# A change to a kernel

A Trainium2 kernel in raw Bass. Each change is traced through the code before it is run; then its result is given, and at the end why.

## The inputs

From the reference program:

~~~python
kernel_name = 'mk_xattn_ffn_d1_seqx_r8_2b48e6'
~~~

The reference program's inputs, by name, type and shape:

~~~text
x: float32 [4, 256, 256]
itok_BxS_13_99985: int32 [4, 256]
ctx_2048: float32 [4, 256, 256]
L0_ffn_gate_w: float32 [8, 256]
L0_ffn_expert_fc1: float32 [8, 176, 256]
L0_ffn_expert_fc2: float32 [8, 176, 256]
L0_ffn_expert_proj: float32 [8, 256, 176]
L0_ffn_shared_fc1: float32 [704, 256]
L0_ffn_shared_fc2: float32 [704, 256]
L0_ffn_shared_proj: float32 [256, 704]
L0_ffn_shared_gate_w: float32 [1, 256]
~~~

## The kernel

This version passes the check below.

~~~python
from contextlib import ExitStack
import concourse.bass as bass
from concourse import mybir
ALU = mybir.AluOpType
ACT = mybir.ActivationFunctionType
AX = mybir.AxisListType
F32 = mybir.dt.float32
F32R = mybir.dt.float32r
BF16 = mybir.dt.bfloat16
I32 = mybir.dt.int32
U32 = mybir.dt.uint32
P = 128
D = 256
KD = D // P
TOK = 1024
NT = TOK // P
HALF = 512
TH = HALF // P
E1 = 4
F1 = 256
VOCAB = 12500
E2 = 8
F2 = 176
FS = 704
NJ1 = E1 * F1 // P
NJS = -(-FS // P)
WT = 3 * D
NB = F2 // 2
WU = KD * 2 * F2
WD = 2 * D
WX = WU + WD
NX = 2 * TOK // P + E2 - 1
ROW = D + 2
OOB = 4096.0
GW = 16
NG = 10
EPS = 1e-5
LAG = {"u1": 3, "us": 2}
RING = max(LAG.values()) + 1
NSTAGE = 3
CH = 4
LOADS = [(c, min(CH, NX - c)) for c in range(0, NX, CH)]
def schedule():
    h1 = [("u1", 0, j) for j in range(NJ1)], [("u1", 1, j) for j in range(NJ1)]
    sh = [("us", 0, j) for j in range(NJS)], [("us", 1, j) for j in range(NJS)]
    return ([("t", 0, 0), ("t", 1, 0)] + h1[0] + h1[1][:6] + [("t", 0, 0)] + h1[1][6:] + sh[0][:1] + [("r", 0, 0)]
            + sh[0][1:4] + [("t", 1, 0)] + sh[0][4:5] + [("r", 1, 0)] + sh[0][5:] + sh[1][:1] + [("p", 0, 0)]
            + sh[1][1:])
STEPS = schedule()
UNITS = [i for i, s in enumerate(STEPS) if s[0][0] == "u"]
T_STEPS = [i for i, s in enumerate(STEPS) if s[0] == "t"]
def ends_group(u):
    kind, _, j = STEPS[UNITS[u]]
    return j % (F1 // P) == F1 // P - 1 if kind == "u1" else j == NJS - 1
GROUP_END = [u for u in range(len(UNITS)) if ends_group(u)]
NG1 = 2 * E1
def downs():
    after, u, lag = [], 0, 0
    for i, (kind, _, _) in enumerate(STEPS):
        lag = LAG.get(kind, lag)
        end = len(UNITS) if i == len(STEPS) - 1 else sum(s + lag <= i for s in UNITS)
        after.append(list(range(u, max(u, end))))
        u = max(u, end)
    return after
DOWNS = downs()
def group_of(u):
    return sum(ends_group(v) for v in range(u))
def first_of_group(u):
    return u == 0 or ends_group(u - 1)
def t_index(i):
    return sum(s[0] == "t" for s in STEPS[:i])
NSTG = E1 + NJS + E2
FIRST = 2
SPLIT_UNITS = [0, 2, 3, 5, 6, 8, 9, 11, 12, 14, 16, 17, 18, 19, 20, 21]
SPLITS = {UNITS[u]: FIRST + k for k, u in enumerate(SPLIT_UNITS)}
NORM_STEP = {n: next(i for i, d in enumerate(DOWNS) if GROUP_END[E1 * (n - 1) - 1] in d) for n in (2, 3)}
def program(nc, x, ids, ctx_t, ws, wx, gate, out):
    with ExitStack() as ctx:
        def sb(name, shape, dt):
            return ctx.enter_context(nc.sbuf_tensor(name, shape, dt))
        def sem(name):
            return ctx.enter_context(nc.semaphore(name))
        w_hi = sb("w_hi", [P, E2 * WX], F32R)
        w_lo = sb("w_lo", [P, E2 * WX], F32R)
        W1 = E1 * KD * F1
        w1_hi, w1_lo = [w[:, E2 * WX - W1:].rearrange("p (e k f) -> p e k f", e=E1, k=KD) for w in (w_hi, w_lo)]
        wx_hi, wx_lo = [w[:].rearrange("p (e c) -> p e c", e=E2) for w in (w_hi, w_lo)]
        ws_hi = sb("ws_hi", [P, NJS, WT], F32R)
        ws_lo = sb("ws_lo", [P, NJS, WT], F32R)
        g_raw = sb("g_raw", [P, KD, NG], F32)
        g_hi = sb("g_hi", [P, KD, NG], F32R)
        g_lo = sb("g_lo", [P, KD, NG], F32R)
        stage = sb("stage", [P, NSTAGE, WX], F32)
        xs = sb("xs", [P, NT, D], F32)
        xn = sb("xn", [P, NT, ROW], F32)
        xt_hi = sb("xt_hi", [P, KD, TOK], F32R)
        xt_lo = sb("xt_lo", [P, KD, TOK], F32R)
        idt = sb("idt", [P, NT], I32)
        eid = sb("eid", [P, NT], F32)
        mask = sb("mask", [P, E1, NT], F32)
        work = sb("work", [P, 4, HALF], F32)
        sg = work[:, 0:2]
        hf = work[:, 2:4]
        h_hi = sb("h_hi", [P, RING, HALF], F32R)
        h_lo = sb("h_lo", [P, RING, HALF], F32R)
        xr = sb("xr", [P, 2, CH, ROW], F32)
        xp_hi, xp_lo = [a[:, :, 0:D].rearrange("p r (k n) -> p r k n", k=KD) for a in (h_hi, h_lo)]
        hp_hi, hp_lo = [a[0:NB, :, D:2 * D].rearrange("p r (b n) -> p r b n", b=2) for a in (h_hi, h_lo)]
        sp_ = sb("sp_", [P, 2, F2], F32)
        hp = sb("hp", [P, 2, F2], F32)
        yp = sb("yp", [P, 3, D], F32)
        fill = sb("fill", [P, ROW], F32)
        ident = sb("ident", [P, P], F32)
        iota8 = sb("iota8", [P, E2], F32)
        iota_j = sb("iota_j", [P, NX, E2], F32)
        upper = sb("upper", [P, P], BF16)
        ones = sb("ones", [P, P], BF16)
        ones8 = sb("ones8", [P, E2], F32)
        half_neg = sb("half_neg", [P, TH], F32)
        st = sb("st", [P, NT, 6], F32)
        mv = sb("mv", [P, NT, 2], F32)
        ve = sb("ve", [P, NT], F32)
        rstd = sb("rstd", [P, NT], F32)
        mx = sb("mx", [P, NT], F32)
        logit = sb("logit", [P, NT, NG], F32)
        lg = sb("lg", [P, NT, E2], F32)
        ee = sb("ee", [P, NT, E2], F32)
        eg = sb("eg", [P, NT], F32)
        gs = sb("gs", [P, NT], F32)
        es = sb("es", [P, NT], F32)
        m8 = sb("m8", [P, NT, 8], F32)
        i8 = sb("i8", [P, NT, 8], U32)
        i8f = sb("i8f", [P, NT, 8], F32)
        prob = sb("prob", [P, NT, 2], F32)
        first = sb("first", [P, NT], F32)
        second = sb("second", [P, NT], F32)
        wt = sb("wt", [P, NT, 2], F32)
        tmp = sb("tmp", [P, NT, 2], F32)
        oh = sb("oh", [P, 2, NT, E2], F32)
        chosen = sb("chosen", [P, NT, E2], BF16)
        n_i = sb("n_i", [P, E2], I32)
        n_t = sb("n_t", [P, E2], F32)
        end_t = sb("end_t", [P, E2], F32)
        start = sb("start", [P, E2], F32)
        place_e = sb("place_e", [P, NT, E2], F32)
        place_f = sb("place_f", [P, 2, NT], F32)
        place = sb("place", [P, 2, NT], I32)
        past = sb("past", [P, NX, E2], F32)
        te = sb("te", [P, NX], F32)
        te2 = sb("te2", [P, NX], F32)
        te_i = sb("te_i", [P, NX], I32)
        row = sb("row", [P, NX], I32)
        slot = [[ctx.enter_context(nc.psum_tensor(f"slot{i}_{b}", [P, HALF], F32)) for b in range(3)]
                for i in range(2)]
        yb = [ctx.enter_context(nc.psum_tensor(f"y{b}", [P, 2, D], F32)) for b in range(TH // 2)]
        ybanks = [yb, [slot[i][2][:].rearrange("p (t d) -> p t d", t=2) for i in range(2)]]
        rows_in = nc.dram_tensor("rows_in", (NX * P, ROW), F32).ap()
        rows_out = nc.dram_tensor("rows_out", (2 * TOK, D), F32).ap()
        x_in = [sem(f"x_in{q}") for q in range(NT // 2)]
        g_in = sem("g_in")
        ids_in = sem("ids_in")
        stage_in = [sem(f"stage_in{i}") for i in range(NSTAGE)]
        consts = sem("consts")
        fill_ok = sem("fill_ok")
        filled = sem("filled")
        lo_ok = sem("lo_ok")
        whi_ok = sem("whi_ok")
        ghi_ok = sem("ghi_ok")
        g_ok = sem("g_ok")
        ve_ok = sem("ve_ok")
        rstd_ok = sem("rstd_ok")
        xn_ok = sem("xn_ok")
        z_ok = sem("z_ok")
        drained = sem("drained")
        thi_ok = sem("thi_ok")
        silu_ok = sem("silu_ok")
        hhi_ok = sem("hhi_ok")
        hlo_ok = sem("hlo_ok")
        down_ok = sem("down_ok")
        y_free = sem("y_free")
        lg_ok = sem("lg_ok")
        exp_ok = sem("exp_ok")
        chosen_ok = sem("chosen_ok")
        place_ok = sem("place_ok")
        tiles_ok = sem("tiles_ok")
        sent = sem("sent")
        rows_ok = [sem(f"rows_ok{i}") for i in range(2)]
        xt_ok = sem("xt_ok")
        xhi_ok = sem("xhi_ok")
        xlo_ok = sem("xlo_ok")
        up_ok = sem("up_ok")
        sp_ok = sem("sp_ok")
        hp_ok = sem("hp_ok")
        ht_ok = sem("ht_ok")
        hphi_ok = sem("hphi_ok")
        hplo_ok = sem("hplo_ok")
        yd_ok = sem("yd_ok")
        yp_ok = sem("yp_ok")
        row_ok = sem("row_ok")
        back = [sem(f"back{i}") for i in range(3)]
        pair_in = [sem(f"pair_in{i}") for i in range(3)]
        chain = sem("chain")
        out_ok = sem("out_ok")
        stored = sem("stored")
        xf = x.rearrange("(t p) d -> p t d", p=P)
        of = out.rearrange("(t p) d -> p t d", p=P)
        LATE = NSTG - -(-W1 // WX)
        def stage_views(n):
            raw = stage[:, n % NSTAGE]
            if n < E1:
                raw = raw[:, 0:KD * F1].rearrange("p (k f) -> p k f", k=KD)
                return ctx_t[:, n], raw, w1_hi[:, n], w1_lo[:, n]
            if n < E1 + NJS:
                j = n - E1
                return ws[j], raw[:, 0:WT], ws_hi[:, j], ws_lo[:, j]
            e = n - E1 - NJS
            return wx[e], raw, wx_hi[:, e], wx_lo[:, e]
        def pair_buf(q):
            return stage[:, q % 3, 0:4 * D].rearrange("p (t c) -> p t c", t=2)
        def split_done(eng, n):
            eng.wait_ge(lo_ok, n + 1)
        block = ctx.enter_context(nc.Block())
        @block.sync
        def _(sp):
            for q in range(NT // 2):
                sp.dma_start(xs[:, 2 * q:2 * q + 2], xf[:, 2 * q:2 * q + 2]).then_inc(x_in[q], 16)
            for n in range(NSTG):
                if n >= NSTAGE:
                    split_done(sp, n - NSTAGE)
                src, dst, _, _ = stage_views(n)
                sp.dma_start(dst, src).then_inc(stage_in[n % NSTAGE], 16)
                if n == 0:
                    sp.dma_start(idt[:], ids).then_inc(ids_in, 16)
                if n == 1:
                    sp.dma_start(g_raw[:], gate).then_inc(g_in, 16)
                if n == 3:
                    sp.wait_ge(fill_ok, 2)
                    sp.dma_start(rows_in.rearrange("(j p) c -> p j c", p=P),
                                 fill[:].unsqueeze(1).broadcast_to([P, NX, ROW])).then_inc(filled, 16)
            sp.wait_ge(sent, 16 * 2 * NT)
            for c, (j0, nj) in enumerate(LOADS):
                if c >= 2:
                    sp.wait_ge(xt_ok, LOADS[c - 1][0])
                    sp.wait_ge(row_ok, LOADS[c - 1][0])
                sp.dma_start(xr[:, c % 2, 0:nj], rows_in.rearrange("(j p) c -> p j c", p=P)[:, j0:j0 + nj])\
                    .then_inc(rows_ok[c % 2], 16)
            for i in range(3):
                sp.wait_ge(back[i], 16 * len(range(i, NX, 3)))
            pairs = rows_out.rearrange("(t p k) d -> p t (k d)", p=P, k=2)
            for q in range(NT // 2):
                if q >= 3:
                    sp.wait_ge(out_ok, 2 * (q - 2))
                sp.dma_start(pair_buf(q), pairs[:, 2 * q:2 * q + 2]).then_inc(pair_in[q % 3], 16)
            for q in range(NT // 2):
                sp.wait_ge(out_ok, 2 * q + 2)
                sp.dma_start(of[:, 2 * q:2 * q + 2], xs[:, 2 * q:2 * q + 2]).then_inc(stored, 16)
            sp.wait_ge(stored, 16 * NT // 2)
        @block.gpsimd
        def _(pool):
            nc.gpsimd.memset(half_neg[:], -0.5)
            nc.gpsimd.memset(ident[:], 0.0)
            nc.gpsimd.memset(ones8[:], 1.0)
            nc.gpsimd.memset(ones[:], 1.0)
            nc.gpsimd.memset(upper[:], 1.0)
            nc.gpsimd.memset(fill[:, 0:D], 0.0).then_inc(fill_ok, 1)
            nc.gpsimd.memset(fill[:, D:ROW], OOB).then_inc(fill_ok, 1)
            nc.gpsimd.iota(iota8[:], pattern=[[1, E2]], base=0, channel_multiplier=0,
                           allow_small_or_imprecise_dtypes=True)
            nc.gpsimd.iota(iota_j[:], pattern=[[1, NX], [0, E2]], base=0, channel_multiplier=0,
                           allow_small_or_imprecise_dtypes=True)
            nc.gpsimd.iota(xn[:, :, D], pattern=[[2 * P, NT]], base=0, channel_multiplier=2,
                           allow_small_or_imprecise_dtypes=True).then_inc(consts, 1)
            pool.wait_ge(consts, 1)
            nc.gpsimd.affine_select(out=ident[:], in_=ident[:], compare_op=ALU.not_equal, fill=1.0,
                                    base=0, pattern=[[-1, P]], channel_multiplier=1)
            nc.gpsimd.affine_select(out=upper[:], in_=upper[:], compare_op=ALU.is_gt, fill=0.0, base=0,
                                    pattern=[[1, P]], channel_multiplier=-1).then_inc(consts, 1)
            def rstds(n):
                t = TH * (n % 2)
                pool.wait_ge(ve_ok, n + 1)
                nc.gpsimd.tensor_tensor(rstd[:, t:t + TH], ve[:, t:t + TH], half_neg[:],
                                        ALU.pow).then_inc(rstd_ok, 1)
            def split_lo(n):
                _, raw, hi, lo = stage_views(n)
                pool.wait_ge(whi_ok, n + 1)
                nc.gpsimd.tensor_tensor(lo, raw, hi.bitcast(F32), ALU.subtract).then_inc(lo_ok, 1)
            rstds(0)
            rstds(1)
            for n in range(FIRST):
                split_lo(n)
            for i in range(len(STEPS)):
                for n in (2, 3):
                    if i == NORM_STEP[n]:
                        rstds(n)
                if i in SPLITS:
                    split_lo(SPLITS[i])
            pool.wait_ge(place_ok, 1)
            pool.wait_ge(filled, 16)
            for t in range(NT):
                for k in range(2):
                    nc.gpsimd.indirect_dma_start(
                        out=rows_in, out_offset=bass.IndirectOffsetOnAxis(ap=place[:, k, t:t + 1].bitcast(U32), axis=0),
                        in_=xn[:, t], in_offset=None).then_inc(sent, 16)
            for j in range(NX):
                pool.wait_ge(yp_ok, j + 1)
                pool.wait_ge(row_ok, j + 1)
                nc.gpsimd.indirect_dma_start(
                    out=rows_out, out_offset=bass.IndirectOffsetOnAxis(ap=row[:, j:j + 1].bitcast(U32), axis=0),
                    in_=yp[:, j % 3], in_offset=None, bounds_check=2 * TOK - 1, oob_is_err=False)\
                    .then_inc(back[j % 3], 16)
        @block.scalar
        def _(act):
            def split_hi(n):
                _, raw, hi, _ = stage_views(n)
                if n == LATE:
                    act.wait_ge(down_ok, 2 * NJ1)
                act.wait_ge(stage_in[n % NSTAGE], 16 * (n // NSTAGE + 1))
                nc.scalar.copy(hi, raw).then_inc(whi_ok, 1)
            split_hi(0)
            u = 0
            pending = []
            def split_h(v):
                act.wait_ge(drained, UNITS[v] + 1)
                if v >= RING:
                    act.wait_ge(down_ok, v - RING + 1)
                nc.scalar.copy(h_hi[:, v % RING], hf[:, v % 2]).then_inc(hhi_ok, 1)
            for i, (kind, h, j) in enumerate(STEPS):
                s = slot[i % 2]
                act.wait_ge(z_ok, i + 1)
                if kind == "t":
                    n = t_index(i)
                    cols = slice(h * HALF, (h + 1) * HALF)
                    for k in range(KD):
                        nc.scalar.copy(xt_hi[:, k, cols], s[k][:]).then_inc(thi_ok, 1)
                    if n == 0:
                        split_hi(1)
                elif kind == "r":
                    if h:
                        act.wait_ge(lg_ok, 1)
                        nc.scalar.activation(ee[:], lg[:], ACT.Exp).then_inc(exp_ok, 1)
                        nc.scalar.activation(eg[:], logit[:, :, E2], ACT.Exp, scale=-1.0).then_inc(exp_ok, 1)
                elif kind == "p":
                    pass
                else:
                    if u >= 2:
                        act.wait_ge(drained, UNITS[u - 2] + 1)
                    nc.scalar.activation(sg[:, u % 2], s[0][:], ACT.Silu).then_inc(silu_ok, 1)
                    pending.append(u)
                    u += 1
                if len(pending) > 1 or (pending and kind in "trp"):
                    split_h(pending.pop(0))
                if i in SPLITS:
                    split_hi(SPLITS[i])
                if i == 1:
                    act.wait_ge(g_in, 16)
                    nc.scalar.copy(g_hi[:], g_raw[:]).then_inc(ghi_ok, 1)
            for v in pending:
                split_h(v)
            def rows_hi(j):
                act.wait_ge(xt_ok, j + 1)
                if j >= 3:
                    act.wait_ge(up_ok, j - 2)
                nc.scalar.copy(xp_hi[:, j % 3], slot[j % 2][0][:, 0:D].rearrange("p (k n) -> p k n", k=KD))\
                    .then_inc(xhi_ok, 1)
            def gate_silu(j):
                act.wait_ge(up_ok, j + 1)
                if j >= 2:
                    act.wait_ge(hp_ok, j - 1)
                nc.scalar.activation(sp_[:, j % 2], slot[j % 2][1][:, 0:F2], ACT.Silu).then_inc(sp_ok, 1)
            def hidden_hi(j):
                act.wait_ge(ht_ok, j + 1)
                if j >= 3:
                    act.wait_ge(yd_ok, j - 2)
                nc.scalar.copy(hp_hi[:, j % 3], slot[j % 2][2][0:NB, 0:D].rearrange("p (b n) -> p b n", b=2))\
                    .then_inc(hphi_ok, 1)
            act.wait_ge(down_ok, len(UNITS))
            rows_hi(0)
            rows_hi(1)
            for j in range(NX + 1):
                if j < NX:
                    gate_silu(j)
                if j + 2 < NX:
                    rows_hi(j + 2)
                if j:
                    hidden_hi(j - 1)
        @block.vector
        def _(dve):
            links = [0]
            def link(ins):
                links[0] += 1
                ins.then_inc(chain, 1)
                dve.wait_ge(chain, links[0])
            def statistics(n):
                t0 = TH * (n % 2)
                for t in range(t0, t0 + TH):
                    if n < 2 and t % 2 == 0:
                        dve.wait_ge(x_in[t // 2], 16)
                    last = nc.vector.bn_stats(st[:, t], xs[:, t])
                link(last)
                for t in range(t0, t0 + TH):
                    last = nc.vector.bn_aggr(mv[:, t], st[:, t])
                link(last)
                nc.vector.tensor_scalar(ve[:, t0:t0 + TH], mv[:, t0:t0 + TH, 1], EPS, None,
                                        ALU.add).then_inc(ve_ok, 1)
            def normalize(n):
                dve.wait_ge(rstd_ok, n + 1)
                if n >= 2:
                    dve.wait_ge(z_ok, T_STEPS[n - 2] + 1)
                for t in range(TH * (n % 2), TH * (n % 2) + TH):
                    nc.vector.tensor_scalar(xn[:, t, 0:D], xs[:, t], mv[:, t, 0:1], rstd[:, t:t + 1],
                                            ALU.subtract, ALU.mult).then_inc(xn_ok, 1)
            def masks():
                dve.wait_ge(ids_in, 16)
                link(nc.vector.tensor_scalar(eid[:], idt[:], float(VOCAB // E1), None, ALU.is_ge))
                for k in (2, 3):
                    link(nc.vector.scalar_tensor_tensor(eid[:], idt[:], float(k * (VOCAB // E1)), eid[:],
                                                        ALU.is_ge, ALU.add))
                for e in range(E1):
                    last = nc.vector.tensor_scalar(mask[:, e], eid[:], float(e), None, ALU.is_equal)
                link(last)
            def split_h(v):
                dve.wait_ge(hhi_ok, v + 1)
                nc.vector.tensor_tensor(h_lo[:, v % RING], hf[:, v % 2], h_hi[:, v % RING].bitcast(F32),
                                        ALU.subtract).then_inc(hlo_ok, 1)
            def drain_y(g, h):
                dve.wait_ge(down_ok, GROUP_END[g] + 1)
                if g:
                    dve.wait_ge(y_free, g)
                for t in range(TH):
                    n = h * TH + t
                    y = ybanks[g % 2][t // 2][:, t % 2]
                    weight = mask[:, g % E1, n:n + 1] if g < NG1 else gs[:, n:n + 1]
                    ins = nc.vector.scalar_tensor_tensor(xs[:, n], y, weight, xs[:, n], ALU.mult, ALU.add)
                ins.then_inc(y_free, 1)
            statistics(0)
            normalize(0)
            statistics(1)
            normalize(1)
            masks()
            u = 0
            pending = []
            for i, (kind, h, j) in enumerate(STEPS):
                s = slot[i % 2]
                dve.wait_ge(z_ok, i + 1)
                if kind == "t":
                    n = t_index(i)
                    cols = slice(h * HALF, (h + 1) * HALF)
                    for k in range(KD):
                        dve.wait_ge(thi_ok, KD * n + k + 1)
                        last = nc.vector.tensor_tensor(xt_lo[:, k, cols], s[k][:],
                                                       xt_hi[:, k, cols].bitcast(F32), ALU.subtract)
                    last.then_inc(drained, 1)
                    if n == 1:
                        dve.wait_ge(ghi_ok, 1)
                        nc.vector.tensor_tensor(g_lo[:], g_raw[:], g_hi[:].bitcast(F32),
                                                ALU.subtract).then_inc(g_ok, 1)
                elif kind == "r":
                    nc.vector.tensor_copy(logit[:, h * TH:(h + 1) * TH],
                                          s[0][:, 0:TH * GW].rearrange("p (t g) -> p t g", g=GW)[:, :, 0:NG])\
                        .then_inc(drained, 1)
                if kind == "r" and h:
                    dve.wait_ge(drained, i + 1)
                    link(nc.vector.tensor_reduce(mx[:], logit[:, :, 0:E2], AX.X, ALU.max))
                    nc.vector.tensor_tensor(lg[:], logit[:, :, 0:E2],
                                            mx[:].unsqueeze(2).broadcast_to([P, NT, E2]),
                                            ALU.subtract).then_inc(lg_ok, 1)
                    dve.wait_ge(exp_ok, 2)
                    link(nc.vector.tensor_scalar(gs[:], eg[:], 1.0, None, ALU.add))
                    link(nc.vector.reciprocal(gs[:], gs[:]))
                    link(nc.vector.tensor_reduce(es[:], ee[:], AX.X, ALU.add))
                    link(nc.vector.reciprocal(es[:], es[:]))
                    for t in range(NT):
                        last = nc.vector.max(m8[:, t], ee[:, t])
                    link(last)
                    for t in range(NT):
                        last = nc.vector.max_index(i8[:, t], m8[:, t], ee[:, t])
                    link(last)
                    link(nc.vector.tensor_copy(i8f[:], i8[:]))
                    for k in range(2):
                        last = nc.vector.tensor_tensor(oh[:, k], iota8[:].unsqueeze(1).broadcast_to([P, NT, E2]),
                                                       i8f[:, :, k:k + 1].broadcast_to([P, NT, E2]), ALU.is_equal)
                    link(last)
                    nc.vector.tensor_tensor(chosen[:], oh[:, 0], oh[:, 1], ALU.add).then_inc(chosen_ok, 1)
                    nc.vector.tensor_tensor(xn[:, :, D + 1], i8f[:, :, 0], i8f[:, :, 1], ALU.add)
                    nc.vector.tensor_tensor(prob[:], m8[:, :, 0:2], es[:].unsqueeze(2).broadcast_to([P, NT, 2]), ALU.mult)
                    link(nc.vector.tensor_tensor(first[:], i8f[:, :, 0], i8f[:, :, 1], ALU.is_lt))
                    link(nc.vector.tensor_scalar(second[:], first[:], -1.0, 1.0, ALU.mult, ALU.add))
                    for k in range(2):
                        nc.vector.tensor_tensor(wt[:, :, k], prob[:, :, k], first[:], ALU.mult)
                        last = nc.vector.tensor_tensor(tmp[:, :, k], prob[:, :, 1 - k], second[:], ALU.mult)
                    link(last)
                    link(nc.vector.tensor_tensor(wt[:], wt[:], tmp[:], ALU.add))
                elif kind == "p":
                    count = s[1][:, 0:E2]
                    link(nc.vector.tensor_scalar(n_i[:], count, float(P - 1), None, ALU.add))
                    link(nc.vector.tensor_scalar(n_i[:], n_i[:], P.bit_length() - 1, None, ALU.arith_shift_right))
                    link(nc.vector.tensor_copy(n_t[:], n_i[:]))
                    link(nc.vector.tensor_tensor_scan(end_t[:], ones8[:], n_t[:], 0.0, ALU.mult, ALU.add))
                    link(nc.vector.tensor_tensor(start[:], end_t[:], n_t[:], ALU.subtract))
                    link(nc.vector.tensor_scalar(start[:], start[:], float(P), None, ALU.mult))
                    nc.vector.tensor_tensor(place_e[:], s[0][:, 0:NT * E2].rearrange("p (t e) -> p t e", e=E2),
                                            start[:].unsqueeze(1).broadcast_to([P, NT, E2]),
                                            ALU.add).then_inc(drained, 1)
                    dve.wait_ge(drained, i + 1)
                    for k in range(2):
                        last = nc.vector.tensor_tensor(oh[:, k], oh[:, k], place_e[:], ALU.mult)
                    link(last)
                    link(nc.vector.tensor_reduce(place_f[:], oh[:], AX.X, ALU.add))
                    nc.vector.tensor_copy(place[:], place_f[:]).then_inc(place_ok, 1)
                    link(nc.vector.tensor_tensor(past[:], end_t[:].unsqueeze(1).broadcast_to([P, NX, E2]), iota_j[:],
                                                 ALU.is_le))
                    link(nc.vector.tensor_reduce(te[:], past[:], AX.X, ALU.add))
                    link(nc.vector.tensor_scalar(te[:], te[:], float(E2 - 1), None, ALU.min))
                    nc.vector.tensor_scalar(te2[:], te[:], 2.0, None, ALU.mult)
                    nc.vector.tensor_copy(te_i[:], te[:]).then_inc(tiles_ok, 1)
                    dve.wait_ge(tiles_ok, 1)
                elif kind[0] == "u":
                    dve.wait_ge(silu_ok, u + 1)
                    b = s[0] if kind == "u1" else s[1]
                    if u >= 2:
                        dve.wait_ge(hlo_ok, u - 1)
                    nc.vector.tensor_tensor(hf[:, u % 2], sg[:, u % 2], b[:],
                                            ALU.mult).then_inc(drained, 1)
                    pending.append(u)
                    u += 1
                if len(pending) > 1 or (pending and kind in "trp"):
                    split_h(pending.pop(0))
                for n in (2, 3):
                    if i == NORM_STEP[n] + 1:
                        normalize(n)
                for g, end in enumerate(GROUP_END):
                    if end in DOWNS[i] and i < len(STEPS) - 1:
                        drain_y(g, STEPS[UNITS[end]][1])
                        if g in (E1 - 1, NG1 - 1):
                            dve.wait_ge(y_free, g + 1)
                            statistics(2 + g // E1)
            for v in pending:
                split_h(v)
            drain_y(NG1 + 1, 1)
            def rows_lo(j):
                dve.wait_ge(xhi_ok, j + 1)
                nc.vector.tensor_tensor(xp_lo[:, j % 3], slot[j % 2][0][:, 0:D].rearrange("p (k n) -> p k n", k=KD),
                                        xp_hi[:, j % 3].bitcast(F32), ALU.subtract).then_inc(xlo_ok, 1)
            def row_numbers(j):
                c = j // CH
                dve.wait_ge(rows_ok[c % 2], 16 * (c // 2 + 1))
                tail = xr[:, c % 2, j % CH, D:ROW]
                nc.vector.scalar_tensor_tensor(row[:, j:j + 1], tail[:, 1:2], te2[:, j:j + 1], tail[:, 0:1],
                                               ALU.is_lt, ALU.add).then_inc(row_ok, 1)
            def hidden(j):
                dve.wait_ge(sp_ok, j + 1)
                if j >= 2:
                    dve.wait_ge(ht_ok, j - 1)
                nc.vector.tensor_tensor(hp[:, j % 2], sp_[:, j % 2], slot[j % 2][1][:, F2:2 * F2],
                                        ALU.mult).then_inc(hp_ok, 1)
            def hidden_lo(j):
                dve.wait_ge(hphi_ok, j + 1)
                nc.vector.tensor_tensor(hp_lo[:, j % 3], slot[j % 2][2][0:NB, 0:D].rearrange("p (b n) -> p b n", b=2),
                                        hp_hi[:, j % 3].bitcast(F32), ALU.subtract).then_inc(hplo_ok, 1)
            def result(j):
                dve.wait_ge(yd_ok, j + 1)
                if j >= 3:
                    dve.wait_ge(back[j % 3], 16 * (j // 3))
                nc.vector.tensor_copy(yp[:, j % 3], yb[j % 2][:, 0]).then_inc(yp_ok, 1)
            rows_lo(0)
            rows_lo(1)
            for j in range(NX + 2):
                if j < NX:
                    row_numbers(j)
                    hidden(j)
                if j + 2 < NX:
                    rows_lo(j + 2)
                if 1 <= j <= NX:
                    hidden_lo(j - 1)
                if j >= 2:
                    result(j - 2)
            for t in range(NT):
                q = t // 2
                dve.wait_ge(pair_in[q % 3], 16 * (q // 3 + 1))
                pair = pair_buf(q)[:, t % 2].rearrange("p (k d) -> p k d", k=2)
                link(nc.vector.scalar_tensor_tensor(xs[:, t], pair[:, 0], wt[:, t, 0:1], xs[:, t], ALU.mult, ALU.add))
                nc.vector.scalar_tensor_tensor(xs[:, t], pair[:, 1], wt[:, t, 1:2], xs[:, t], ALU.mult,
                                               ALU.add).then_inc(out_ok, 1)
        @block.tensor
        def _(pe):
            def three(ps, lhs, rhs, start, stop):
                (lh, ll), (rh, rl) = lhs, rhs
                nc.tensor.matmul(ps, lh, rh, start=start, stop=False, skip_group_check=True)
                nc.tensor.matmul(ps, lh, rl, start=False, stop=False, skip_group_check=True)
                return nc.tensor.matmul(ps, ll, rh, start=False, stop=stop, skip_group_check=True)
            def down(u):
                kind, h, j = STEPS[UNITS[u]]
                pe.wait_ge(hlo_ok, u + 1)
                g = group_of(u)
                if first_of_group(u) and g >= 2:
                    pe.wait_ge(y_free, g - 1)
                for t in range(TH):
                    cols = slice(t * P, t * P + P)
                    if kind == "u1":
                        w = [a[:, j * P // F1, j % KD, :] for a in (w1_hi, w1_lo)]
                    else:
                        w = [a[:, j, 2 * D:3 * D] for a in (ws_hi, ws_lo)]
                    last = three(ybanks[g % 2][t // 2][:, t % 2], [a[:, u % RING, cols] for a in (h_hi, h_lo)], w,
                                 first_of_group(u) and t % 2 == 0, ends_group(u))
                last.then_inc(down_ok, 1)
            for i, (kind, h, j) in enumerate(STEPS):
                s = slot[i % 2]
                if i >= 2:
                    pe.wait_ge(drained, i - 1)
                cols = slice(h * HALF, (h + 1) * HALF)
                if kind == "t":
                    n = t_index(i)
                    pe.wait_ge(xn_ok, TH * (n + 1))
                    pe.wait_ge(consts, 2)
                    for k in range(KD):
                        for t in range(TH):
                            last = nc.tensor.transpose(s[k][:, t * P:t * P + P], xn[:, h * TH + t, k * P:k * P + P],
                                                       ident[:])
                elif kind == "r":
                    pe.wait_ge(drained, T_STEPS[2 + h] + 1)
                    pe.wait_ge(g_ok, 1)
                    for t in range(TH):
                        at = h * HALF + t * P
                        for k in range(KD):
                            last = three(s[0][:, t * GW:t * GW + NG],
                                         [a[:, k, at:at + P] for a in (xt_hi, xt_lo)],
                                         [a[:, k, :] for a in (g_hi, g_lo)], k == 0, k == KD - 1)
                elif kind == "p":
                    pe.wait_ge(chosen_ok, 1)
                    flat = chosen[:].rearrange("p t e -> p (t e)")
                    nc.tensor.matmul(s[0][:, 0:NT * E2], upper[:], flat, start=True, stop=False, skip_group_check=True)
                    for d in range(1, NT):
                        nc.tensor.matmul(s[0][:, d * E2:NT * E2], ones[:], flat[:, 0:(NT - d) * E2],
                                         start=False, stop=d == NT - 1, skip_group_check=True)
                    for t in range(NT):
                        last = nc.tensor.matmul(s[1][:, 0:E2], ones[:], chosen[:, t], start=t == 0, stop=t == NT - 1)
                else:
                    if kind == "u1":
                        pe.wait_ge(drained, T_STEPS[h] + 1)
                        split_done(pe, j * P // F1)
                        tiles = [(0, [[a[:, j * P // F1, k, (j % 2) * P:(j % 2) * P + P] for a in (w1_hi, w1_lo)]
                                      for k in range(KD)])]
                    else:
                        pe.wait_ge(drained, T_STEPS[2 + h] + 1)
                        split_done(pe, E1 + j)
                        tiles = [(b, [[a[:, j, b * D + k * P:b * D + k * P + P] for a in (ws_hi, ws_lo)]
                                      for k in range(KD)]) for b in range(2)]
                    for b, w in tiles:
                        for k in range(KD):
                            last = three(s[b][:], w[k], [a[:, k, cols] for a in (xt_hi, xt_lo)],
                                         k == 0, k == KD - 1)
                last.then_inc(z_ok, 1)
                for u in DOWNS[i]:
                    down(u)
            def rows_t(j):
                c = j // CH
                pe.wait_ge(rows_ok[c % 2], 16 * (c // 2 + 1))
                if j < 2:
                    pe.wait_ge(drained, len(STEPS) - j % 2)
                else:
                    pe.wait_ge(xlo_ok, j - 1)
                for k in range(KD):
                    last = nc.tensor.transpose(slot[j % 2][0][:, k * P:k * P + P],
                                               xr[:, c % 2, j % CH, k * P:k * P + P], ident[:])
                last.then_inc(xt_ok, 1)
            def up(j, e):
                pe.wait_ge(xlo_ok, j + 1)
                if j >= 2:
                    pe.wait_ge(hp_ok, j - 1)
                for k in range(KD):
                    w = [a[:, bass.ds(e * WX + k * 2 * F2, 2 * F2)] for a in (w_hi, w_lo)]
                    last = three(slot[j % 2][1][:, 0:2 * F2], [a[:, j % 3, k] for a in (xp_hi, xp_lo)], w,
                                 k == 0, k == KD - 1)
                last.then_inc(up_ok, 1)
            def hidden_t(j):
                pe.wait_ge(hp_ok, j + 1)
                if j >= 2:
                    pe.wait_ge(hplo_ok, j - 1)
                else:
                    pe.wait_ge(y_free, NG1 + 2)
                for b in range(2):
                    last = nc.tensor.transpose(slot[j % 2][2][0:NB, b * P:b * P + P], hp[:, j % 2, b * NB:(b + 1) * NB],
                                               ident[:])
                last.then_inc(ht_ok, 1)
            def down_x(j, e):
                pe.wait_ge(hplo_ok, j + 1)
                if j >= 2:
                    pe.wait_ge(yp_ok, j - 1)
                else:
                    pe.wait_ge(y_free, NG1 + 2)
                for b in range(2):
                    w = [a[0:NB, bass.ds(e * WX + WU + b * D, D)] for a in (w_hi, w_lo)]
                    last = three(yb[j % 2][:, 0], [a[:, j % 3, b] for a in (hp_hi, hp_lo)], w, b == 0, b == 1)
                last.then_inc(yd_ok, 1)
            rows_t(0)
            rows_t(1)
            pe.wait_ge(tiles_ok, 1)
            split_done(pe, NSTG - 1)
            regs = [pe.alloc_register(f"expert{j}") for j in range(NX)]
            nc.tensor.load(regs, te_i[0:1, 0:NX])
            expert = {}
            for j in range(NX + 2):
                if j < NX:
                    expert[j] = nc.tensor.snap(regs[j], min_val=0, max_val=E2 - 1)
                    up(j, expert[j])
                if j + 2 < NX:
                    rows_t(j + 2)
                if 1 <= j <= NX:
                    hidden_t(j - 1)
                if j >= 2:
                    down_x(j - 2, expert[j - 2])
def kernel(**inputs):
    import numpy as np
    import concourse.bacc as bacc
    from concourse import mybir as mb
    from concourse.bass_utils import run_bass_kernel_spmd
    x = np.ascontiguousarray(inputs["x"]).reshape(TOK, D)
    ids = np.ascontiguousarray(inputs["itok_BxS_13_99985"]).reshape(TOK)
    ctx_t = np.ascontiguousarray(np.asarray(inputs["ctx_2048"]).reshape(E1, F1, KD, P).transpose(3, 0, 2, 1))
    def blocks(a):
        a = a.reshape(*a.shape[:-1], KD, P)
        return np.moveaxis(a, -3, -1).swapaxes(-3, -2)
    def padded(a):
        return np.concatenate([a, np.zeros((NJS * P - FS, D), np.float32)]).reshape(NJS, P, D)
    ws = np.zeros((NJS, P, WT), np.float32)
    for b, name in enumerate(("shared_fc1", "shared_fc2")):
        ws[:, :, b * D:(b + 1) * D] = blocks(padded(np.asarray(inputs["L0_ffn_" + name]))).reshape(NJS, P, D)
    ws[:, :, 2 * D:] = padded(np.asarray(inputs["L0_ffn_shared_proj"]).T)
    wx = np.zeros((E2, P, WX), np.float32)
    up = wx[:, :, :WU].reshape(E2, P, KD, 2, F2)
    for b, name in enumerate(("expert_fc1", "expert_fc2")):
        up[:, :, :, b] = blocks(np.asarray(inputs["L0_ffn_" + name]))
    wx[:, :, :WU] = up.reshape(E2, P, WU)
    proj = np.asarray(inputs["L0_ffn_expert_proj"]).reshape(E2, D, 2, NB)
    wx[:, :NB, WU:] = proj.transpose(0, 3, 2, 1).reshape(E2, NB, WD)
    gate = np.zeros((P, KD, NG), np.float32)
    gate[:, :, :E2] = np.asarray(inputs["L0_ffn_gate_w"]).reshape(E2, KD, P).transpose(2, 1, 0)
    gate[:, :, E2] = np.asarray(inputs["L0_ffn_shared_gate_w"]).reshape(KD, P).T
    nc = bacc.Bacc("TRN2", target_bir_lowering=False, num_devices=1)
    arrays = {"x_in_dram": x, "ids_dram": ids.reshape(NT, P).T.copy(), "ctx_t_dram": ctx_t, "ws_dram": ws, "wx_dram": wx, "gate_dram": gate}
    args = [nc.dram_tensor(k, a.shape, mb.dt.from_np(a.dtype), kind="ExternalInput").ap() for k, a in arrays.items()]
    out = nc.dram_tensor("out_dram", (TOK, D), mb.dt.float32, kind="ExternalOutput").ap()
    program(nc, *args, out)
    r = run_bass_kernel_spmd(nc, [arrays], core_ids=[0])
    return r.results[0]["out_dram"].reshape(inputs["x"].shape)
~~~

## The check

Each version is built for the chip and then run in the instruction-level simulator with its race detector on. The run must end, and the outputs must be finite and agree with the reference within bounds. A version can fail by a data race, a semaphore race, a deadlock, NaN or inf, wrong values, a read of memory that it has not written, or a refusal by the build. The simulator fills memory that was never written with NaN and refuses most reads of bytes that still belong to an earlier tile.

## Change 1, to the kernel above

~~~diff
--- before.py
+++ after.py
@@ -43,12 +43,13 @@
 def schedule():
     h1 = [("u1", 0, j) for j in range(NJ1)], [("u1", 1, j) for j in range(NJ1)]
     sh = [("us", 0, j) for j in range(NJS)], [("us", 1, j) for j in range(NJS)]
-    return ([("t", 0, 0), ("t", 1, 0)] + h1[0] + h1[1][:6] + [("t", 0, 0)] + h1[1][6:] + sh[0][:1] + [("r", 0, 0)]
-            + sh[0][1:4] + [("t", 1, 0)] + sh[0][4:5] + [("r", 1, 0)] + sh[0][5:] + sh[1][:1] + [("p", 0, 0)]
-            + sh[1][1:])
+    return ([("t", 0, 0)] + h1[0][:1] + [("t", 1, 0)] + h1[0][1:] + h1[1][:6] + [("t", 0, 0)] + h1[1][6:]
+            + sh[0][:1] + [("r", 0, 0)] + sh[0][1:4] + [("t", 1, 0)] + sh[0][4:5] + [("r", 1, 0)] + sh[0][5:]
+            + [("p", 0, 0)] + sh[1])
 STEPS = schedule()
 UNITS = [i for i, s in enumerate(STEPS) if s[0][0] == "u"]
 T_STEPS = [i for i, s in enumerate(STEPS) if s[0] == "t"]
+P_STEP = STEPS.index(("p", 0, 0))
 def ends_group(u):
     kind, _, j = STEPS[UNITS[u]]
     return j % (F1 // P) == F1 // P - 1 if kind == "u1" else j == NJS - 1
@@ -121,7 +122,6 @@
         mv = sb("mv", [P, NT, 2], F32)
         ve = sb("ve", [P, NT], F32)
         rstd = sb("rstd", [P, NT], F32)
-        mx = sb("mx", [P, NT], F32)
         logit = sb("logit", [P, NT, NG], F32)
         lg = sb("lg", [P, NT, E2], F32)
         ee = sb("ee", [P, NT, E2], F32)
@@ -129,6 +129,7 @@
         gs = sb("gs", [P, NT], F32)
         es = sb("es", [P, NT], F32)
         m8 = sb("m8", [P, NT, 8], F32)
+        top = sb("top", [P, NT, 2], F32)
         i8 = sb("i8", [P, NT, 8], U32)
         i8f = sb("i8f", [P, NT, 8], F32)
         prob = sb("prob", [P, NT, 2], F32)
@@ -334,14 +335,7 @@
                         nc.scalar.copy(xt_hi[:, k, cols], s[k][:]).then_inc(thi_ok, 1)
                     if n == 0:
                         split_hi(1)
-                elif kind == "r":
-                    if h:
-                        act.wait_ge(lg_ok, 1)
-                        nc.scalar.activation(ee[:], lg[:], ACT.Exp).then_inc(exp_ok, 1)
-                        nc.scalar.activation(eg[:], logit[:, :, E2], ACT.Exp, scale=-1.0).then_inc(exp_ok, 1)
-                elif kind == "p":
-                    pass
-                else:
+                elif kind[0] == "u":
                     if u >= 2:
                         act.wait_ge(drained, UNITS[u - 2] + 1)
                     nc.scalar.activation(sg[:, u % 2], s[0][:], ACT.Silu).then_inc(silu_ok, 1)
@@ -351,7 +345,12 @@
                     split_h(pending.pop(0))
                 if i in SPLITS:
                     split_hi(SPLITS[i])
-                if i == 1:
+                if i == P_STEP - 1:
+                    act.wait_ge(lg_ok, 1)
+                    nc.scalar.activation(ee[:], lg[:], ACT.Exp)
+                    nc.scalar.activation(top[:], tmp[:], ACT.Exp)
+                    nc.scalar.activation(eg[:], logit[:, :, E2], ACT.Exp, scale=-1.0).then_inc(exp_ok, 1)
+                if i == T_STEPS[1]:
                     act.wait_ge(g_in, 16)
                     nc.scalar.copy(g_hi[:], g_raw[:]).then_inc(ghi_ok, 1)
             for v in pending:
@@ -422,6 +421,39 @@
                 dve.wait_ge(hhi_ok, v + 1)
                 nc.vector.tensor_tensor(h_lo[:, v % RING], hf[:, v % 2], h_hi[:, v % RING].bitcast(F32),
                                         ALU.subtract).then_inc(hlo_ok, 1)
+            def choose(h):
+                t = slice(h * TH, (h + 1) * TH)
+                for n in range(h * TH, (h + 1) * TH):
+                    last = nc.vector.max(m8[:, n], logit[:, n, 0:E2])
+                link(last)
+                for n in range(h * TH, (h + 1) * TH):
+                    last = nc.vector.max_index(i8[:, n], m8[:, n], logit[:, n, 0:E2])
+                link(last)
+                link(nc.vector.tensor_copy(i8f[:, t], i8[:, t]))
+                for k in range(2):
+                    last = nc.vector.tensor_tensor(oh[:, k, t], iota8[:].unsqueeze(1).broadcast_to([P, TH, E2]),
+                                                   i8f[:, t, k:k + 1].broadcast_to([P, TH, E2]), ALU.is_equal)
+                link(last)
+                nc.vector.tensor_tensor(chosen[:, t], oh[:, 0, t], oh[:, 1, t], ALU.add).then_inc(chosen_ok, 1)
+                link(nc.vector.tensor_tensor(xn[:, t, D + 1], i8f[:, t, 0], i8f[:, t, 1], ALU.add))
+            def exponents():
+                nc.vector.tensor_tensor(tmp[:], m8[:, :, 0:2], m8[:, :, 0:1].broadcast_to([P, NT, 2]), ALU.subtract)
+                nc.vector.tensor_tensor(lg[:], logit[:, :, 0:E2], m8[:, :, 0:1].broadcast_to([P, NT, E2]),
+                                        ALU.subtract).then_inc(lg_ok, 1)
+            def probabilities():
+                dve.wait_ge(exp_ok, 1)
+                nc.vector.tensor_scalar(gs[:], eg[:], 1.0, None, ALU.add)
+                nc.vector.tensor_tensor(first[:], i8f[:, :, 0], i8f[:, :, 1], ALU.is_lt)
+                link(nc.vector.tensor_reduce(es[:], ee[:], AX.X, ALU.add))
+                nc.vector.reciprocal(gs[:], gs[:])
+                nc.vector.reciprocal(es[:], es[:])
+                link(nc.vector.tensor_scalar(second[:], first[:], -1.0, 1.0, ALU.mult, ALU.add))
+                link(nc.vector.tensor_tensor(prob[:], top[:], es[:].unsqueeze(2).broadcast_to([P, NT, 2]), ALU.mult))
+                for k in range(2):
+                    nc.vector.tensor_tensor(wt[:, :, k], prob[:, :, k], first[:], ALU.mult)
+                    last = nc.vector.tensor_tensor(tmp[:, :, k], prob[:, :, 1 - k], second[:], ALU.mult)
+                link(last)
+                link(nc.vector.tensor_tensor(wt[:], wt[:], tmp[:], ALU.add))
             def drain_y(g, h):
                 dve.wait_ge(down_ok, GROUP_END[g] + 1)
                 if g:
@@ -435,8 +467,6 @@
             statistics(0)
             normalize(0)
             statistics(1)
-            normalize(1)
-            masks()
             u = 0
             pending = []
             for i, (kind, h, j) in enumerate(STEPS):
@@ -450,7 +480,10 @@
                         last = nc.vector.tensor_tensor(xt_lo[:, k, cols], s[k][:],
                                                        xt_hi[:, k, cols].bitcast(F32), ALU.subtract)
                     last.then_inc(drained, 1)
+                    if n == 0:
+                        normalize(1)
                     if n == 1:
+                        masks()
                         dve.wait_ge(ghi_ok, 1)
                         nc.vector.tensor_tensor(g_lo[:], g_raw[:], g_hi[:].bitcast(F32),
                                                 ALU.subtract).then_inc(g_ok, 1)
@@ -458,38 +491,8 @@
                     nc.vector.tensor_copy(logit[:, h * TH:(h + 1) * TH],
                                           s[0][:, 0:TH * GW].rearrange("p (t g) -> p t g", g=GW)[:, :, 0:NG])\
                         .then_inc(drained, 1)
-                if kind == "r" and h:
                     dve.wait_ge(drained, i + 1)
-                    link(nc.vector.tensor_reduce(mx[:], logit[:, :, 0:E2], AX.X, ALU.max))
-                    nc.vector.tensor_tensor(lg[:], logit[:, :, 0:E2],
-                                            mx[:].unsqueeze(2).broadcast_to([P, NT, E2]),
-                                            ALU.subtract).then_inc(lg_ok, 1)
-                    dve.wait_ge(exp_ok, 2)
-                    link(nc.vector.tensor_scalar(gs[:], eg[:], 1.0, None, ALU.add))
-                    link(nc.vector.reciprocal(gs[:], gs[:]))
-                    link(nc.vector.tensor_reduce(es[:], ee[:], AX.X, ALU.add))
-                    link(nc.vector.reciprocal(es[:], es[:]))
-                    for t in range(NT):
-                        last = nc.vector.max(m8[:, t], ee[:, t])
-                    link(last)
-                    for t in range(NT):
-                        last = nc.vector.max_index(i8[:, t], m8[:, t], ee[:, t])
-                    link(last)
-                    link(nc.vector.tensor_copy(i8f[:], i8[:]))
-                    for k in range(2):
-                        last = nc.vector.tensor_tensor(oh[:, k], iota8[:].unsqueeze(1).broadcast_to([P, NT, E2]),
-                                                       i8f[:, :, k:k + 1].broadcast_to([P, NT, E2]), ALU.is_equal)
-                    link(last)
-                    nc.vector.tensor_tensor(chosen[:], oh[:, 0], oh[:, 1], ALU.add).then_inc(chosen_ok, 1)
-                    nc.vector.tensor_tensor(xn[:, :, D + 1], i8f[:, :, 0], i8f[:, :, 1], ALU.add)
-                    nc.vector.tensor_tensor(prob[:], m8[:, :, 0:2], es[:].unsqueeze(2).broadcast_to([P, NT, 2]), ALU.mult)
-                    link(nc.vector.tensor_tensor(first[:], i8f[:, :, 0], i8f[:, :, 1], ALU.is_lt))
-                    link(nc.vector.tensor_scalar(second[:], first[:], -1.0, 1.0, ALU.mult, ALU.add))
-                    for k in range(2):
-                        nc.vector.tensor_tensor(wt[:, :, k], prob[:, :, k], first[:], ALU.mult)
-                        last = nc.vector.tensor_tensor(tmp[:, :, k], prob[:, :, 1 - k], second[:], ALU.mult)
-                    link(last)
-                    link(nc.vector.tensor_tensor(wt[:], wt[:], tmp[:], ALU.add))
+                    choose(h)
                 elif kind == "p":
                     count = s[1][:, 0:E2]
                     link(nc.vector.tensor_scalar(n_i[:], count, float(P - 1), None, ALU.add))
@@ -528,6 +531,10 @@
                 for n in (2, 3):
                     if i == NORM_STEP[n] + 1:
                         normalize(n)
+                if i == P_STEP - 1:
+                    exponents()
+                if i == P_STEP + 1:
+                    probabilities()
                 for g, end in enumerate(GROUP_END):
                     if end in DOWNS[i] and i < len(STEPS) - 1:
                         drain_y(g, STEPS[UNITS[end]][1])
@@ -626,7 +633,7 @@
                                          [a[:, k, at:at + P] for a in (xt_hi, xt_lo)],
                                          [a[:, k, :] for a in (g_hi, g_lo)], k == 0, k == KD - 1)
                 elif kind == "p":
-                    pe.wait_ge(chosen_ok, 1)
+                    pe.wait_ge(chosen_ok, 2)
                     flat = chosen[:].rearrange("p t e -> p (t e)")
                     nc.tensor.matmul(s[0][:, 0:NT * E2], upper[:], flat, start=True, stop=False, skip_group_check=True)
                     for d in range(1, NT):
~~~

### Trace

1. Hunks, in order.
 - `schedule()`: step order; `P_STEP` is new.
 - `mx` goes; `top` [128,8,2] F32 is added.
 - ACT: the "r" branch's Exps move to `i == P_STEP - 1`, with one `exp_ok` increment; the `g_hi` copy moves to `T_STEPS[1]`.
 - DVE: adds `choose(h)`, `exponents`, `probabilities`. They touch m8, i8, i8f, oh, chosen, xn column 257, tmp, lg, gs, es, first, second, prob, wt.
 - DVE: `normalize(1)` and `masks()` move into t steps 0 and 1; the old routing block is removed.
 - PE: `chosen_ok` wait goes from 1 to 2.

2. Schedule by number (NJ1=8, NJS=6). Steps: 0 t, 1 u1(0,0), 2 t, 3–9 u1 h0, 10–15 u1 h1, 16 t, 17–18 u1, 19 us, 20 r, 21–23 us, 24 t, 25 us, 26 r, 27 us, 28 p, 29–34 us. There are 35 steps and 28 units, as before. T_STEPS=[0,2,16,24]. Units 0..7 sit at 1,3..9; unit 15 at 18; unit 20 at 25; 21 at 27; 22 at 29.

3. Can steps 0–2 deadlock?
 - PE step 0 needs `xn_ok` 4 from `normalize(0)`, which is still before the loop.
 - PE step 1 needs `drained` 1 (DVE step 0) and `lo_ok` 1. Pool runs `rstds(0)`, `rstds(1)`, then `split_lo(0)`; `rstds(1)` needs `ve_ok` 2, and `statistics(1)` still precedes the loop.
 - DVE runs `normalize(1)` after incrementing `drained` in step 0, so `xn_ok` reaches 8 with no dependence on step 2, which is where PE waits for 8.
 - Pool's `split_lo(1)` needs `whi_ok` 2, from ACT step 0. SPLITS[1]=2, so ACT issues `split_hi(2)` at step 1; stage load 2 has no wait.
 The startup closes.

4. Does the early unit 0 upset `pending`? ACT and DVE both hold [0] after step 1 and flush it at t step 2. ACT's `split_h(0)` waits `drained` 2, which DVE's step 1 gives; DVE's step 2 then runs `masks()`, waits `ghi_ok`, and later waits `hhi_ok` 1. ACT produces both in step 2 without waiting for DVE past `drained` 2. `down(0)` falls in DOWNS[4] and asks `hlo_ok` 1. Unit 2 at step 4 asks `hlo_ok` 1; unit 3 asks 2, given by the pop at step 4. Ring reuse: `split_h(4)` at step 8 asks `down_ok` 1, which PE issues at step 4.

5. Moved `masks()`: is any mask read sooner? The first `drain_y` is group 0, whose end is unit 1 (step 3), in DOWNS[6]. The mask writes are linked in DVE step 2, so they are complete.

6. xt reuse: steps 16 and 24 overwrite the h0 and h1 columns. The last u1 readers are steps 9 and 18, and `z_ok` on step 16 or 24 follows them, because the Trainium skill states that MATMULs complete in program order. PE's `drained` waits use `T_STEPS[h]+1`, so 3 for h=1: correct with step 2. `normalize(3)` waits `z_ok` 3, i.e. after the step 2 transposes.

7. NORM_STEP: unit 7 (step 9, lag 3) gives 12; unit 15 (step 18, lag 2) gives 20. `rstds(2)` at Pool step 12 needs `statistics(2)` in DVE step 12; `normalize(2)` runs at 13, ahead of t step 16. `normalize(3)` runs at 21, ahead of 24.

8. `choose(0)` at step 20: DVE waits `drained` 21 after the `logit` copy, so the logits have landed. max→link→max_index→link→i8f→link→oh→link→chosen: each read follows a link. The slices t are 0:4, then 4:8. Each max takes 8 values, as the old form did. `iota8` is ordered by `consts` through PE's wait and `z_ok`. Column D+1 of xn is outside what `normalize` writes (0:D) and what transposes read; scatter reads it after `place_ok`, later on DVE.

9. p step 28 uses slot 0; PE waits `drained` 27, so step 26 (slot 0, r) is evacuated, and step 27 is in slot 1. `chosen_ok` is incremented by both halves, steps 20 and 26, so wait 2 covers the whole of `chosen`. PE needs nothing later than DVE step 26. Group 8 accumulates in `yb`, not slot banks 0 or 1.

10. Could ACT and DVE wait on each other at step 27? ACT issues Silu(21), then `split_hi(17)`, then waits `lg_ok` 1. DVE at 27 needs only `z_ok` 28, `silu_ok` 22 and `hlo_ok` 20, then runs `exponents()`. `pending` is [21] on both, so neither splits there. SPLITS[27]=17 needs a stage freed by `lo_ok` 15, from steps long before; LATE=16 lands at step 25 and needs `down_ok` 16, given in DOWNS[20]. No cycle.

11. Is `tmp` safe for ACT, since only `lg` increments? `tmp` is issued before `lg` on DVE; the skill calls that queue strict FIFO and its pipe drains per op, so the `lg_ok` increment covers `tmp` as well. `eg` reads logit, already awaited by `drained` 27 on DVE before `lg_ok`. The single `exp_ok` on the last of three ACT ops covers `ee` and `top` similarly. Both follow the kernel's increment on the last op of an in-order run.

12. `probabilities()` at DVE step 29 waits `exp_ok` 1, so rewriting `tmp` comes after ACT's read. link(es) completes gs-add, first and es; link(second) completes both reciprocals; prob is linked before wt/tmp; tmp is linked before the final add. Are `gs` reads late enough? Group 8 ends at unit 21 (step 27), in DOWNS[29]; `drain_y(8)` stands after `probabilities()` within step 29, so it sees a finished `gs`. Group 9 drains after the loop.

13. Values: `top`=exp(m8[:2]−m8[0]), with `es` the sum of exp(logit−max); prob equals the old ee-top2/es. Exp is monotone, so the choice is the same apart from ties. wt arithmetic is unchanged.

14. Tail: `rows_t(0)` and `rows_t(1)` wait `drained` 35 and 34, steps 34 and 33, matching slots 0 and 1. `down(21)` at PE step 29 wants `hlo_ok` 22, flushed in DVE step 28, after PE's `z_ok` 29 exists. `split_h(25)` at 33 wants `down_ok` 22, issued in step 29. Space: `top` 64 bytes less `mx` 32; negligible.

15. No fault was found. The riskiest access is ACT's read of `tmp` and DVE's later rewrite of it, closed by `.then_inc(lg_ok, 1)` after `tmp` and `dve.wait_ge(exp_ok, 1)`; next is `gs` in `drain_y(8)`, closed by the order inside step 29. A pass is expected.

Verdict before the run: it passes the check (chance of passing: 88 in 100).

### Result

The version passed the check.

## Why change 1 passed

A near version read memory that it had not written, or went out of bounds:

~~~text
RuntimeError: Attempt to read data for sbuf tensor gs (id: 44) accessed memory that's uninitialized
~~~

From that version to this one:

~~~diff
--- before.py
+++ after.py
@@ -346,5 +346,5 @@
                 if i in SPLITS:
                     split_hi(SPLITS[i])
-                if i == P_STEP + 1:
+                if i == P_STEP - 1:
                     act.wait_ge(lg_ok, 1)
                     nc.scalar.activation(ee[:], lg[:], ACT.Exp)
@@ -532,7 +532,7 @@
                     if i == NORM_STEP[n] + 1:
                         normalize(n)
+                if i == P_STEP - 1:
+                    exponents()
                 if i == P_STEP + 1:
-                    exponents()
-                if i == P_STEP + 2:
                     probabilities()
                 for g, end in enumerate(GROUP_END):
~~~

The easiest break is `gs`. The "us" group of h=0 is group 8; its last unit, 21, is step 27, and with lag 2 it falls in `DOWNS[29]`. So DVE runs `drain_y(8, 0)` in step 29, and for `g >= NG1` the weight is `gs[:, n:n + 1]`. `P_STEP` is 28. Here `if i == P_STEP + 1:` runs `probabilities()` in step 29, above the drain loop, and that call is the only writer of `gs`. Its reciprocal completes at a later `link`.

The near version called `probabilities()` at `P_STEP + 2`, step 30, one step after the drain. The message names `gs` as read uninitialized, which fits that read exactly. Its `exponents()` and ACT's Exps ran at step 29; this version has both at `P_STEP - 1`, step 27. ACT there waits `lg_ok`, which DVE gives in step 27 from logits already awaited, so `exp_ok` can arrive before step 29 without a cycle.

The deciding rule is from the code: DVE's program order places the writer of `gs` ahead of its first reader. The message confirms it. In the kernel before the change, `gs` was written in the second "r" step, ahead of that drain.

The trace in hindsight. The forecast was right. Step 12 decided it: unit 21, step 27, `DOWNS[29]`, and `drain_y(8)` placed after `probabilities()`. Step 15 ranked `tmp` above `gs`; the near run failed on `gs`.

Step 4 is false in "`split_h(4)` at step 8": unit 4 is step 6, and the pop comes at step 7. Its `down_ok` 1 is still issued in step 4, so the close stands.

Step 11 leans on the per-op DRAIN, which the Trainium skill says is not a data-visibility fence. The pass settles that `tmp` and `ee` raise no race in the simulator; on the chip that ordering is not run. The pass also settles the startup and step 27 deadlock doubts.

To carry over. When a computation is postponed in a step schedule with lagged consumers, compute the step of each result's first reader from the lag, and check that the writer stands earlier in that engine's program, including the order of calls within one step.
